# A change to a kernel

A Trainium2 kernel in raw Bass. Each change is traced through the code before it is run; then its result is given, and at the end why.

## The inputs

From the reference program:

~~~python
kernel_name = 'mk_macaron_d1_jaxref_r4_fe6fb5'
~~~

The reference program's inputs, by name, type and shape:

~~~text
L0_attn_u: float32 [2, 1024, 512]
L0_attn_W_in: float32 [2320, 512]
L0_attn_conv_w: float32 [1280, 1, 4]
L0_attn_conv_b: float32 [1280]
L0_attn_dt_bias: float32 [16]
L0_attn_A_log: float32 [16]
L0_attn_D: float32 [16]
L0_attn_norm_w: float32 [1024]
L0_attn_W_out: float32 [512, 1024]
L0_ffn_W_router: float32 [512, 8]
L0_ffn_We_gate: float32 [8, 512, 352]
L0_ffn_We_up: float32 [8, 512, 352]
L0_ffn_We_down: float32 [8, 352, 512]
L0_ffn_Ws_gate: float32 [512, 704]
L0_ffn_Ws_up: float32 [512, 704]
L0_ffn_Ws_down: float32 [704, 512]
~~~

## The kernel

This version passes the check below. Parts that the changes do not touch are left out, as marked.

~~~python
import concourse.bass as bass
from concourse import mybir
P = 128
D = 512
KD = D // P
TOK = 2048
NT = TOK // P
NB = 4
TB = NT // NB
BATCH = 2
BPB = NB // BATCH
TPB = NT // BATCH
# ... lines 13 to 31 left out
assert len(STEPS) == SLOTS and sorted(s + a for s, c in TILES for a in range(c)) == list(range(SLOTS))
LAST = [n for n, (j, a) in enumerate(STEPS) if a == TILES[j][1] - 1]
def pieces_at(n):
    j, a = STEPS[n]
    if j % 3 == 0:
        found = [(2, j), (0, j + 1)] if a == 0 else [(1, j + 1), (2, j + 1)]
    elif j % 3 == 1:
        found = [(0, j + 1), (1, j + 1)] if a == 0 else [(0, j + 2), (2, j + 1)]
    else:
        found = [(1, j + 1)]
    return [(piece, t) for piece, t in found if t]
FCH = [(0, 128), (128, 128), (256, 96)]
NF = len(FCH)
HEADS = 16
HD = 64
DI = HEADS * HD
KI = DI // P
NCH = 10
TAPS = 4
# ... lines 51 to 56 stand in the diff
DECAY_FLOOR = -120.0
MASKED = -30000.0
HALVES = [(0, 0), (0, 1), (1, 0)]
LOG1P = [1.0 / (2 * k + 1) for k in range(1, 9)]
PLAN = ("ffn", "mixer", "ffn")
class Chain:
    def __init__(self, eng, sem):
        self.eng, self.sem, self.count, self.turn = eng, sem, 0, 0
    def mark(self, ins):
        ins.then_inc(self.sem, 1)
        self.count += 1
    def join(self):
        self.eng.wait_ge(self.sem, self.turn + self.count)
    def step(self, ins):
        self.mark(ins)
        self.join()
    def enter(self, i, per_turn):
        self.turn, self.start, self.per_turn = i * per_turn, self.count, per_turn
    def leave(self, turns):
        assert self.count - self.start == self.per_turn, self.count - self.start
        self.count += (turns - 1) * self.per_turn
        self.turn = 0
def program(nc, x, w_router, w_gate, w_up, w_down, w_in, w_dt, conv, heads, norm_w, w_out, out):
    token_x = nc.dram_tensor("token_x", (TOK, D), mybir.dt.float32, kind="Internal").ap()
    routed_y = nc.dram_tensor("routed_y", (SLOTS * P, D), mybir.dt.float32, kind="Internal").ap()
    F, R, B16, U32 = mybir.dt.float32, mybir.dt.float32r, mybir.dt.bfloat16, mybir.dt.uint32
    F16 = mybir.dt.float16
    ACT, ALU, AX = mybir.ActivationFunctionType, mybir.AluOpType, mybir.AxisListType
    def sb(name, shape, dt=F):
        return nc.alloc_sbuf_tensor(name, shape, dt)
    def sem(name):
        return nc.alloc_semaphore(name)
    def each(ap, n):
        return ap.rearrange("p (a o) -> p a o", o=1).broadcast_to([P, ap.shape[1], n])
    def some(ap, n):
        return ap.rearrange("p (o a) -> p o a", o=1).broadcast_to([P, n, ap.shape[1]])
    X = sb("X", [P, NT, D])
    ident = sb("ident", [P, P])
# ... lines 95 to 113 left out
    r_sum = sb("r_sum", [P, NT, NE], B16)
    r_cnt = sb("r_cnt", [P, NE])
    r_end = sb("r_end", [P, 2, 2, 4 + NE])
    r_til = sb("r_til", [P, 2, 4 + NE])
    r_exp8 = sb("r_exp8", [P, 8, NE])
    r_pos = sb("r_pos", [P, TOPK * NT])
    slots = sb("slots", [P, TOPK * NT], U32)
    r_te = sb("r_te", [P, SLOTS])
    slot_e = sb("slot_e", [P, SLOTS], U32)
    stri_b = sb("stri_b", [P, P], B16)
    cw = sb("cw", [P, NCH, TAPS + 1])
    hp = sb("hp", [P, 3 * HEADS])
    nw = sb("nw", [P, KI])
    negA = sb("negA", [P, HEADS])
    tri = sb("tri", [P, P])
    tri_b = sb("tri_b", [P, P], B16)
# ... lines 130 to 135 stand in the diff
        def place(name, shape, dt=F):
            size = {F: 4, R: 4, U32: 4, B16: 2, F16: 2}[dt]
            for n in shape[1:]:
                size *= n
            t = nc.alloc_sbuf_tensor_at(name, shape, dt, offset=at[0])
            at[0] += (size + 63) // 64 * 64
            return t
        return place
    ff = placer(arena)
    g_lo, u_lo, d_lo = [None] * RING, [None] * RING, [None] * RING
    g_lo[0] = ff("g_lo0", [P, KD, FE], R)
    u_lo[0] = ff("u_lo0", [P, KD, FE], R)
    d_lo[0] = ff("d_lo0", [P, NF, D], R)
    for m in range(1, RING):
        g_lo[m] = ff(f"g_lo{m}", [P, KD, FE], R)
        u_lo[m] = ff(f"u_lo{m}", [P, KD, FE], R)
    g_hi = ff("g_hi", [P, 2, KD, FE], R)
    u_hi = ff("u_hi", [P, 2, KD, FE], R)
    d_hi = ff("d_hi", [P, 2, NF, D], R)
    for m in range(1, RING):
        d_lo[m] = ff(f"d_lo{m}", [P, NF, D], R)
# ... lines 157 to 160 left out
    gate = ff("gate", [P, 2, D])
    hT = ff("hT", [P, 2, NF, D], R)
    xn = ff("xn", [P, NT, D])
    xs0 = ff("xs0", [P, 2, KD, D], R)
    xs1 = ff("xs1", [P, 2, KD, D], R)
    xs = [xs0, xs1]
    xn_at, xs0_at, xs1_at = (t[:].tensor.manual_sbuf_range[0] for t in (xn, xs0, xs1))
# ... lines 168 to 174 left out
    tmpT = [nc.alloc_sbuf_tensor_at(f"tmpT{h}", [P, D], F, offset=hT_at + (h * NF + NF - 1) * D * 4) for h in range(2)]
    r_in = nc.alloc_sbuf_tensor_at("r_in", [P, SLOTS, NE], F, offset=r_idx[:].tensor.manual_sbuf_range[0])
    r_out = nc.alloc_sbuf_tensor_at("r_out", [P, SLOTS, NE], F, offset=r_a[:].tensor.manual_sbuf_range[0])
    assert r_out[:].tensor.manual_sbuf_range[1] <= r_idx[:].tensor.manual_sbuf_range[0]
    assert r_in[:].tensor.manual_sbuf_range[1] <= r_cmp[:].tensor.manual_sbuf_range[0]
    oh_lo = nc.alloc_sbuf_tensor_at("oh_lo", [P, OHB, OHN, P], F16, offset=r_a[:].tensor.manual_sbuf_range[0])
    oh_hi = nc.alloc_sbuf_tensor_at("oh_hi", [P, OHB, OHN, SLOTS], F16, offset=oh_lo[:].tensor.manual_sbuf_range[1])
    assert oh_hi[:].tensor.manual_sbuf_range[1] <= 229376
    XG = 6
    xg = nc.alloc_sbuf_tensor_at("xg", [P, XG, D], F, offset=xn_at)
    yg = nc.alloc_sbuf_tensor_at("yg", [P, 2, TOPK, D], F, offset=xn_at + 8 * D * 2)
    ys = nc.alloc_sbuf_tensor_at("ys", [P, 2, 2, D], F, offset=xs0_at)
    xgT = nc.alloc_sbuf_tensor_at("xgT", [P, 2, 2, KD, P], R, offset=xs0_at + 8 * D * 2)
    mx = placer(arena)
    NQ = TB * HEADS
    zs = mx("zs", [P, TB, DI])
    wo = mx("wo", [P, 2, KI, D], R)
    xc = mx("xc", [P, NCH, D])
    y = mx("y", [P, 2, DI])
    L = mx("L", [P, HEADS, P])
    GB = mx("GB", [P, 2 * P])
    Bt = GB[:, P:2 * P]
    xdt = mx("xdt", [P, DI])
    xw = mx("xw", [P, DI])
    xD = mx("xD", [P, DI])
    dtT = xD[0:HEADS, 0:D]
    ysq = mx("ysq", [P, DI], B16)
    d_x = mx("d_x", [P, NQ])
    d_e = mx("d_e", [P, NQ])
    d_z = mx("d_z", [P, NQ])
    d_q = mx("d_q", [P, NQ])
    d_p = mx("d_p", [P, NQ])
    dts = mx("dts", [P, NQ])
    d_a = mx("d_a", [P, NQ])
    ncs = mx("ncs", [P, NQ])
    w_raw = mx("w_raw", [P, 2, KD, WU])
    S = mx("S", [P, 2, DI])
    acc = mx("acc", [P, 2, D])
    xn_m = acc
    yT = mx("yT", [P, 2, KI, P], R)
    wdt_raw = mx("wdt_raw", [P, KD, HEADS])
    wdt = mx("wdt", [P, 2, KD, HEADS], R)
# ... lines 217 to 226 stand in the diff
    pre = mx_x("pre", [P, 2, TAPS - 1 + D])
    place_of = lambda t: t[:].tensor.manual_sbuf_range
# ... lines 229 to 235 stand in the diff
    s_x = [sem(f"s_x{b}") for b in range(NB)]
    s_const = sem("s_const")
    c_pool = sem("c_pool")
    c_dve = sem("c_dve")
    c_act = sem("c_act")
    s_ready = sem("s_ready")
    READY = 5
    s_iota = sem("s_iota")
    s_iota_cp = sem("s_iota_cp")
    s_bf = sem("s_bf")
    s_out = sem("s_out")
    l_var = sem("l_var")
    l_rstd = sem("l_rstd")
    l_xn = sem("l_xn")
    l_tp = sem("l_tp")
    l_hi = sem("l_hi")
# ... lines 252 to 302 left out
    m_wdt_lo = sem("m_wdt_lo")
    m_wo_n = sem("m_wo_n")
    m_wo_hi = sem("m_wo_hi")
    m_wo_lo0 = sem("m_wo_lo0")
    m_wo_lo1 = sem("m_wo_lo1")
    m_raw = [sem(f"m_raw{q}") for q in range(2)]
    m_whi = sem("m_whi")
    m_wlo = sem("m_wlo")
    m_cp = sem("m_cp")
    m_pre = sem("m_pre")
    m_conv = sem("m_conv")
    m_xc = sem("m_xc")
    m_dtT = sem("m_dtT")
    m_dtc = sem("m_dtc")
    m_dtp = sem("m_dtp")
    m_dx = sem("m_dx")
# ... lines 319 to 324 stand in the diff
    m_z = sem("m_z")
    m_B = sem("m_B")
    m_L = sem("m_L")
    m_G = sem("m_G")
    m_xt = sem("m_xt")
    m_Bt = sem("m_Bt")
    m_xdt = sem("m_xdt")
    m_xD = sem("m_xD")
    m_xw = sem("m_xw")
    m_C = sem("m_C")
    m_yc = sem("m_yc")
    m_yd = sem("m_yd")
    m_M = sem("m_M")
    m_D = sem("m_D")
    m_Sd = sem("m_Sd")
    m_S = sem("m_S")
# ... lines 341 to 369 left out
        def after(s, n, each_turn, unit=1):
            if n <= 0:
                return
            eng.wait_ge(s, (i * each_turn + n) * unit)
# ... lines 374 to 378 left out
    with block:
        @block.sync
        def _(sp):
# ... lines 382 to 384 left out
            for dst, src in ((wr, w_router), (cw, conv), (hp, heads), (nw, norm_w)):
                sp.dma_start(dst[:], src).then_inc(s_const, 16)
# ... lines 387 to 440 left out
            def mixer(k):
# ... lines 442 to 448 left out
                sp.dma_start(wdt_raw[:], w_dt).then_inc(m_wdt, 16)
# ... lines 450 to 476 left out
        def _(pool):
# ... lines 478 to 488 left out
            own.mark(pool.memset(by_di[:], 1.0 / DI))
            own.mark(pool.memset(ident[:], 0.0))
            own.mark(pool.memset(tri[:], 1.0))
            own.join()
            pool.affine_select(out=ident[:], in_=ident[:], compare_op=ALU.not_equal, fill=1.0, base=0,
# ... lines 494 to 497 left out
            def rsqrt_ln(tiles, signal):
                n = tiles.stop - tiles.start
                own.step(pool.tensor_tensor(rstd[:, tiles], rstd[:, tiles], eps[:].broadcast_to([P, n]), ALU.add))
                pool.tensor_tensor(rstd[:, tiles], rstd[:, tiles], mhalf[:, 0:n], ALU.pow).then_inc(signal, 1)
            def ffn(k):
                nf, nm = phase_counts(k)
                g0 = nf * SETS
                def weights(s):
                    for piece in range(2):
                        pool.wait_ge(f_whi[piece], g0 + s + 1)
                        pool.tensor_tensor(half_of(piece, 1, s), raw_at[piece][s % RING][:],
                                           half_of(piece, 0, s).bitcast(F), ALU.subtract)\
# ... lines 510 to 546 left out
            def mixer(k):
# ... lines 548 to 552 left out
                pool.tensor_tensor(w_hl[:, 0, 1], w_raw[:, 0], w_hl[:, 0, 0].bitcast(F), ALU.subtract).then_inc(m_wlo, 1)
                for piece in range(2):
                    pool.wait_ge(m_wo_hi, piece + 1)
                    pool.tensor_tensor(wo[:, 1, 2 * piece:2 * piece + 2], zs[:, piece].rearrange("p (k n) -> p k n", k=2),
                                       wo[:, 0, 2 * piece:2 * piece + 2].bitcast(F), ALU.subtract).then_inc(m_wo_lo0, 1)
                pool.wait_ge(g_add, nf * TOPK * NT)
                def turn(i):
                    after, settle = loop_waits(pool, i)
                    pool.tensor_tensor(S[:, 0], zero[:].broadcast_to([P, DI]), zero[:].broadcast_to([P, DI]), ALU.add)\
                        .then_inc(m_zero, 1)
                    def unit_lo(w):
                        after(m_whi, w + 1, BPB * NWU)
                        pool.tensor_tensor(w_hl[:, w % 2, 1], w_raw[:, w % 2], w_hl[:, w % 2, 0].bitcast(F),
                                           ALU.subtract).then_inc(m_wlo, 1)
# ... lines 567 to 572 left out
                    for j in range(BPB):
# ... lines 574 to 578 left out
                        for q in range(TB):
                            n = j * TB + q
                            hq = slice(q * HEADS, (q + 1) * HEADS)
# ... lines 582 to 592 left out
                            pool.tensor_tensor(xw[:].rearrange("p (h d) -> p h d", d=HD),
                                               xdt[:].rearrange("p (h d) -> p h d", d=HD),
                                               each(wd[:, hq], HD), ALU.mult).then_inc(m_xw, 1)
# ... lines 596 to 599 left out
                            pool.tensor_tensor(y[:, n % 2], y[:, n % 2], xD[:], ALU.add).then_inc(m_yd, 1)
# ... lines 601 to 604 left out
                    settle((m_C, TPB), (m_S, TPB), (m_conv, BPB * NCH), (m_D, TPB))
# ... lines 606 to 612 left out
        def _(act):
            act.wait_ge(s_const, 4 * 16)
            own = Chain(act, c_act)
            own.step(act.activation(negA[:], hp[:, HEADS:2 * HEADS], ACT.Exp))
            def split_hi(dst, src, signal):
                act.activation(dst, src, ACT.Copy).then_inc(signal, 1)
            def norm_w_out(chunks):
                act.wait_ge(m_wo_raw, 16)
                for c in chunks:
                    w = zs[:, c // 2, c % 2 * D:(c % 2 + 1) * D]
# ... lines 623 to 626 left out
            def ffn(k):
# ... lines 628 to 689 left out
                for job in range(SJ):
                    for c in range(NF):
# ... lines 692 to 697 left out
                        chunk(j0 + job, c, (job * NF + c) % 2, D, (f_dn, (nf * 2 * SJ + job) * TB) if job else None)
# ... lines 699 to 702 left out
                    if job == 0:
                        act.wait_ge(n_sh, nf + 1)
                        act.activation(r_b[:], r_a[:], ACT.Exp).then_inc(n_ex, 1)
# ... lines 706 to 721 left out
                for job in range(SJ):
                    v = (SJ + job) * NF + 1
                    for c in range(NF):
                        chunk(j0 + SJ + job, c, (v + c) % 2, D,
# ... lines 726 to 740 left out
            def mixer(k):
# ... lines 742 to 748 left out
                def turn(i):
                    after, settle = loop_waits(act, i)
                    def unit_hi(w):
                        after(m_raw[w % 2], w // 2 + 1, BPB * NWU // 2, unit=16)
                        if w >= 2:
                            jj, u = divmod(w - 2, NWU)
                            if u < 5:
                                after(m_cp, jj * NCH + 2 * u + 2, BPB * NCH)
# ... lines 757 to 759 left out
                    def conv_in(n, c):
                        b = bank[c % 2]
                        after(m_cp, n + 1, BPB * NCH)
                        after(m_conv, n - 1, BPB * NCH)
                        act.activation(pre[:, c % 2, TAPS - 1:], b[:], ACT.Copy)
                        after(m_xc, n - 1, BPB * NCH)
                        act.activation(acc[:, c % 2], b[:], ACT.Identity, bias=cw[:, c, TAPS:TAPS + 1],
                                       scale=cw[:, c, TAPS - 1:TAPS]).then_inc(m_pre, 1)
                    def conv_out(n, c):
                        after(m_conv, n + 1, BPB * NCH)
# ... lines 770 to 781 left out
                    for j in range(BPB):
                        for u in range(NWU):
                            w = j * NWU + u
                            unit_hi(w + 1)
                            if u < 5:
                                for c in (2 * u, 2 * u + 1):
                                    n = j * NCH + c
                                    conv_in(n, c)
                                    if c == 1:
                                        after(m_D, j * TB, TPB)
                                    if c >= 1:
                                        conv_out(n - 1, c - 1)
                                if u == 0 and j:
                                    y_hi(j * TB - 1)
                                    squares(j * TB - 1)
                                if u == 1:
                                    after(m_dtT, j + 1, BPB)
                                    after(m_yd, j * TB, TPB)
# ... lines 800 to 805 stand in the diff
                                    after(m_yg, j * TB, TPB)
                                for half in range(2):
                                    n = j * 8 + (u - 5) * 2 + half
                                    after(m_zp, n + 1, 8 * BPB)
# ... lines 810 to 818 stand in the diff
                        act.activation(ecs[:], cs, ACT.Exp)
                        act.activation(dec[:], tot, ACT.Exp)
                        act.activation(wd[:], d_p[:], ACT.Exp).then_inc(m_dec, 1)
                        for q in range(TB):
                            n = j * TB + q
                            for g in range(HG):
                                after(m_B, HG * n + g + 1, HG * TPB)
                                after(m_E, n, TPB)
                                for h in range(g * GH, (g + 1) * GH):
                                    ins = act.activation(L[:, h], bank[g % 2][:, (h % GH) * P:(h % GH + 1) * P], ACT.Exp,
                                                         bias=ncs[:, q * HEADS + h:q * HEADS + h + 1])
                                ins.then_inc(m_L, 1)
                                if g == 0:
                                    after(m_G, n + 1, TPB)
                                    after(m_D, n, TPB)
                                    after(m_M, HG * n, HG * TPB)
                                    act.activation(GB[:], bank[3][:, 0:2 * P], ACT.Copy).then_inc(m_Bt, 1)
# ... lines 836 to 843 left out
                    settle((m_zp, 8 * BPB), (m_conv, BPB * NCH), (m_xc, BPB * NCH),
# ... lines 845 to 847 left out
                split_hi(wdt[:, 0], wdt_raw[:], m_wdt_hi)
# ... lines 849 to 853 left out
        def _(dve):
# ... lines 855 to 865 left out
            def ln_scale(dst, xt, s):
                return dve.tensor_scalar(dst, xt, mv[:, s, 0:1], rstd[:, s:s + 1], ALU.subtract, ALU.mult)
            def lo_half(hl_lo, value, hl_hi, signal):
                dve.tensor_tensor(hl_lo, value, hl_hi.bitcast(F), ALU.subtract).then_inc(signal, 1)
            def ffn(k):
# ... lines 871 to 890 left out
                def shift_logits():
# ... lines 892 to 894 left out
                    dve.tensor_tensor(r_a[:], logits, each(r_1[:], NE), ALU.subtract).then_inc(n_sh, 1)
                def choose():
# ... lines 897 to 910 left out
                    own.step(dve.tensor_tensor(r_msk[:], some(iota[:, 0:NE], TOPK * NT),
                                               each(r_exp[:].rearrange("p s t -> p (s t)"), NE), ALU.is_equal))
                    dve.tensor_tensor(r_sum[:], r_msk[:, 0:NT], r_msk[:, NT:2 * NT], ALU.add).then_inc(n_msk, 1)
                def place_rows():
# ... lines 915 to 922 left out
                    own.step(dve.tensor_tensor(steps, each(r_cnt[:], NT), some(r_1[:], NE), ALU.is_gt))
# ... lines 924 to 941 left out
                    own.mark(dve.scalar_tensor_tensor(delta, odd_at, float(P), past, ALU.mult, ALU.subtract))
                    own.mark(dve.scalar_tensor_tensor(odd_slot, odd_at, 1.0, odds, ALU.add, ALU.mult))
                    own.mark(dve.tensor_tensor(r_top[:], r_a[:], some(limit, NT), ALU.is_ge))
                    own.mark(dve.tensor_tensor(r_b[:], r_a[:], some(base, NT), ALU.add))
                    own.join()
                    own.mark(dve.tensor_scalar(odd_slot, odd_slot, 1.0, None, ALU.subtract))
                    own.mark(dve.tensor_tensor(r_top[:], r_top[:], some(delta, NT), ALU.mult))
# ... lines 949 to 962 left out
                    own.mark(dve.tensor_tensor(mine, each(iota[:, 0:SLOTS], NE), some(lower, SLOTS), ALU.is_ge))
                    own.mark(dve.tensor_tensor(other, each(iota[:, 0:SLOTS], NE), some(upper, SLOTS), ALU.is_ge))
                    own.join()
                    own.step(dve.tensor_tensor(mine, mine, other, ALU.subtract))
                    own.step(dve.tensor_tensor(other, each(iota[:, 0:SLOTS], NE), some(odd_slot, SLOTS), ALU.is_equal))
                    own.step(dve.tensor_tensor(mine, mine, other, ALU.add))
                    own.step(dve.tensor_tensor(mine, mine, some(iota[:, 0:NE], SLOTS), ALU.mult))
# ... lines 970 to 992 left out
                def down_lo(s):
                    fw, raw, hi, lo = FE - 2 * P, raw_at[2][s % RING][:], half_of(2, 0, s), half_of(2, 1, s)
                    dve.wait_ge(f_whi[2], g0 + s + 1)
                    dve.tensor_tensor(lo[:, 0:2], raw[:, 0:2], hi[:, 0:2].bitcast(F), ALU.subtract)
# ... lines 997 to 1040 left out
                if k == 0:
                    dve.wait_ge(s_iota, 1)
                    own.step(dve.tensor_scalar(iota[:], bank[0][:, 0:P], 1.0, None, ALU.subtract))
                    own.step(dve.scalar_tensor_tensor(token[:], iota[:, 0:NT], float(P), bank[0][:, P:P + NT], ALU.mult, ALU.add))
                    own.step(dve.tensor_scalar(token[:], token[:], 1.0, None, ALU.subtract))
# ... lines 1046 to 1053 left out
                for job in range(SJ):
                    for c in range(NF):
# ... lines 1056 to 1064 left out
                        chunk(j0 + job, c, (job * NF + c) % 2, D)
# ... lines 1066 to 1091 left out
                for job in range(SJ):
                    v = (SJ + job) * NF + 1
                    to_mixer = job == SJ - 1 and PLAN[k + 1:k + 2] == ("mixer",)
                    for c in range(NF):
                        chunk(j0 + SJ + job, c, (v + c) % 2, D)
# ... lines 1097 to 1116 left out
            def mixer(k):
                nf, nm = phase_counts(k)
                wait_residual(dve, k)
                def turn(i):
# ... lines 1121 to 1135 left out
                    for j in range(BPB):
                        def conv(c):
                            n = j * NCH + c
                            after(m_pre, n + 1, BPB * NCH)
                            own.mark(dve.tensor_copy(pre[:, c % 2, 0:TAPS - 1],
                                                     halo[:, c] if j else zero[:].broadcast_to([P, TAPS - 1])))
                            if j < BPB - 1:
                                own.mark(dve.tensor_copy(halo[:, c], pre[:, c % 2, D:D + TAPS - 1]))
                            own.join()
                            for tap in range(TAPS - 1):
                                ins = dve.scalar_tensor_tensor(acc[:, c % 2], pre[:, c % 2, tap:tap + D],
                                                               cw[:, c, tap:tap + 1], acc[:, c % 2], ALU.mult, ALU.add)
                                if tap < TAPS - 2:
                                    own.step(ins)
                            ins.then_inc(m_conv, 1)
                        def softplus():
                            three = lambda t: t[:].rearrange("p (q h) -> p q h", h=HEADS)
                            after(m_dtp, j + 1, BPB)
                            own.step(dve.tensor_tensor(three(d_x), bank[2][:, 0:NQ].rearrange("p (q h) -> p q h", h=HEADS),
                                                       some(hp[:, 0:HEADS], TB), ALU.add))
                            own.step(dve.tensor_scalar(d_q[:], d_x[:], -1.0, None, ALU.mult))
                            dve.tensor_tensor(d_z[:], d_x[:], d_q[:], ALU.min).then_inc(m_dx, 1)
                        def log1p():
                            three = lambda t: t[:].rearrange("p (q h) -> p q h", h=HEADS)
                            after(m_de, j + 1, BPB)
                            own.step(dve.tensor_scalar(d_q[:], d_e[:], 2.0, None, ALU.add))
                            own.step(dve.reciprocal(d_p[:], d_q[:]))
                            own.step(dve.tensor_tensor(d_z[:], d_e[:], d_p[:], ALU.mult))
                            own.step(dve.tensor_tensor(d_q[:], d_z[:], d_z[:], ALU.mult))
                            own.step(dve.tensor_scalar(d_p[:], d_q[:], LOG1P[-1], None, ALU.mult))
                            for c in reversed(LOG1P[:-1]):
                                own.step(dve.scalar_tensor_tensor(d_p[:], d_p[:], c, d_q[:], ALU.add, ALU.mult))
                            own.step(dve.scalar_tensor_tensor(d_p[:], d_p[:], 1.0, d_z[:], ALU.add, ALU.mult))
                            own.step(dve.tensor_scalar(d_x[:], d_x[:], 0.0, None, ALU.max))
# ... lines 1170 to 1180 stand in the diff
                                y_lo(j * TB - 1)
                            if j and c == 3:
                                residual(j * TB - 1)
# ... lines 1184 to 1189 stand in the diff
                        for q in range(TB):
                            n = j * TB + q
                            hq = slice(q * HEADS, (q + 1) * HEADS)
                            HB = HEADS // 2
                            nxt = i * TPB + (n + TB)
                            if j == BPB - 1:
                                nxt = dve.snap(nxt % NT)
                            x_next = X[:, bass.ds(nxt, 1), :].rearrange("p o n -> p (o n)")
                            ln_stats([x_next], [q], l_var)
                            for half in range(2):
                                hs = slice(half * DI // 2, (half + 1) * DI // 2)
                                after(m_xt, 2 * n + half + 1, 2 * TPB)
                                if half == 0:
                                    after(m_xw, n, TPB)
                                    after(m_E, n, TPB)
                                ins = dve.tensor_tensor(heads_of(xdt[:, hs]), heads_of(bank[4 + half][:]),
                                                        each(dts[:, q * HEADS + half * HB:q * HEADS + (half + 1) * HB], HD),
# ... lines 1207 to 1213 left out
                            for half in range(2):
                                hs = slice(half * DI // 2, (half + 1) * DI // 2)
                                ins = dve.tensor_tensor(heads_of(xD[:, hs]), heads_of(bank[4 + half][:]),
                                                        each(hp[:, 2 * HEADS + half * HB:2 * HEADS + (half + 1) * HB], HD),
# ... lines 1218 to 1225 left out
                            for g in range(HG):
                                after(m_L, HG * n + g + 1, HG * TPB)
                                dve.tensor_tensor(L[:, g * GH:(g + 1) * GH], L[:, g * GH:(g + 1) * GH],
                                                  some(GB[:, 0:P], GH), ALU.mult).then_inc(m_M, 1)
# ... lines 1230 to 1235 left out
                            for half in range(2):
                                hs = slice(half * DI // 2, (half + 1) * DI // 2)
                                ins = dve.tensor_tensor(heads_of(y[:, n % 2, hs]), heads_of(bank[6 + half][:]),
                                                        each(ecs[:, q * HEADS + half * HB:q * HEADS + (half + 1) * HB], HD),
# ... lines 1240 to 1248 left out
                            new = S[:, (n + 1) % 2]
                            own.mark(dve.tensor_tensor(new[:, 0:DI // 2], new[:, 0:DI // 2], bank[4][:], ALU.add))
                            dve.tensor_tensor(new[:, DI // 2:DI], new[:, DI // 2:DI], bank[5][:], ALU.add).then_inc(m_S, 1)
                            after(m_E, n + 1, TPB)
                            after(m_yd, n + 1, TPB)
                            own.mark(dve.tensor_tensor(y[:, n % 2, 0:DI // 2], y[:, n % 2, 0:DI // 2], bank[6][:],
                                                       ALU.add))
                            dve.tensor_tensor(y[:, n % 2, DI // 2:DI], y[:, n % 2, DI // 2:DI], bank[7][:], ALU.add)\
                                .then_inc(m_yi, 1)
                    y_lo(TPB - 1)
                    residual(TPB - 1)
                    settle((m_xw, TPB), (m_yd, TPB), (m_E, TPB), (m_F, 2 * TPB), (m_sq, TPB), (m_out, TPB),
                           (m_yg, TPB), (l_tp, TPB))
                for piece in range(2, 4):
                    dve.wait_ge(m_wo_hi, piece + 1)
                    lo_half(wo[:, 1, 2 * piece:2 * piece + 2], zs[:, piece].rearrange("p (k n) -> p k n", k=2),
# ... lines 1265 to 1271 stand in the diff
                own.leave(BATCH)
            dve.wait_ge(s_ready, READY)
# ... lines 1274 to 1279 stand in the diff
                (ffn if what == "ffn" else mixer)(k)
        @block.tensor
        def _(pe):
            pe.wait_ge(s_ready, READY)
            pe.wait_ge(s_bf, 1)
            pe.wait_ge(s_const, 64)
            pe.matmul(bank[0][:, 0:P], ones_b[:], tri_b[:], start=True, stop=True)
            pe.matmul(bank[0][:, P:P + NT], tri_b[:], ones_b[:, 0:NT], start=True, stop=True).then_inc(s_iota, 1)
            def ffn(k):
                nf, nm = phase_counts(k)
                g0, j0 = nf * SETS, nf * JOBS
                wait_residual(pe, k)
                def transpose(bk, src, signal):
                    for c in range(KD):
                        ins = pe.transpose(bank[bk][:, c * P:(c + 1) * P], src[:, c * P:(c + 1) * P], ident[:])
                    ins.then_inc(signal, 1)
# ... lines 1296 to 1313 left out
                def ranks():
# ... lines 1315 to 1318 left out
                    for t in range(NT - 1):
                        pe.matmul(bank[1][:, (t + 1) * NE:NT * NE].rearrange("p (t e) -> p t e", e=NE), ones_b[:],
                                  some(r_sum[:, t], NT - 1 - t), start=False, stop=(t == NT - 2))
                    for t in range(NT):
                        ins = pe.matmul(bank[1][:, NT * NE:NT * NE + NE], ones_b[:], r_sum[:, t],
                                        start=(t == 0), stop=(t == NT - 1))
                    ins.then_inc(n_rank, 1)
                def gate_up(job, c, par, s, x_of, width, beside=None):
# ... lines 1327 to 1329 left out
                    for part, dst in enumerate((bank[par], bank[2 + par])):
                        n = 0
                        for kc in range(KD):
                            for hw, hx in HALVES:
                                ins = pe.matmul(dst[0:fw, 0:width], half_of(part, hw, s)[:, kc, f0:f0 + fw], x_of(hx, kc),
# ... lines 1335 to 1364 left out
                def project(n, dst, piece, signal):
# ... lines 1366 to 1369 left out
                    for kc in range(KD):
                        for hx, hw in HALVES:
                            ins = pe.matmul(dst[:, 0:FE], xgT[:, n % 2, hx, kc], half_of(piece, hw, NS + j)[:, kc],
# ... lines 1373 to 1375 left out
                def hidden_features(n):
                    pe.wait_ge(e_h, s0 + n + 1)
                    for c, (f0, fw) in enumerate(FCH):
                        ins = pe.transpose(bank[HT][0:fw, c * P:(c + 1) * P], gate[:, n % 2, f0:f0 + fw], ident[:])
# ... lines 1380 to 1402 left out
                for job in range(SJ):
# ... lines 1404 to 1413 left out
                    for c in range(NF):
                        gate_up(j0 + job, c, (job * NF + c) % 2, half, x_of, D,
# ... lines 1416 to 1451 left out
                for job in range(SJ):
# ... lines 1453 to 1469 left out
                    for c in range(NF):
                        gate_up(j0 + SJ + job, c, (v + c) % 2, s, x_of, D,
# ... lines 1472 to 1490 left out
            def mixer(k):
                def turn(i):
                    after, settle = loop_waits(pe, i)
                    def y_features(n):
                        after(m_yg, n + 1, TPB)
                        for half in range(2):
                            for c in range(4):
                                ins = pe.transpose(bank[6 + half][:, c * P:(c + 1) * P],
                                                   y[:, n % 2, (4 * half + c) * P:(4 * half + c + 1) * P], ident[:])
                            ins.then_inc(m_F, 1)
                    def project(n):
                        if n % TB == 0:
                            pe.wait_ge(m_wo_lo0, 2)
                            pe.wait_ge(m_wo_lo1, 2)
                            after(m_dec, n // TB + 1, BPB)
                        after(m_res, n, TPB)
                        m = 0
                        for half in range(2):
                            after(m_ylo, 2 * n + half + 1, 2 * TPB)
                            for c in range(4 * half, 4 * half + 4):
                                for hy, hw in HALVES:
                                    ins = pe.matmul(bank[2][:], yT[:, hy, c], wo[:, hw, c],
                                                    start=(m == 0), stop=(m == 3 * KI - 1))
# ... lines 1514 to 1519 stand in the diff
                            after(m_wlo, w + 1, BPB * NWU)
                            wt = w_hl[:, w % 2]
                            if u < 5:
                                for c in (2 * u, 2 * u + 1):
                                    n = j * NCH + c
                                    if c < 2:
                                        after(m_L, HG * j * TB, HG * TPB)
                                        after(m_pre, j * NCH, BPB * NCH)
                                    else:
                                        after(m_pre, n - 1, BPB * NCH)
                                    m = 0
                                    for kc in range(KD):
                                        for hw, hx in HALVES:
                                            ins = pe.matmul(bank[c % 2][:], wt[:, hw, kc, (c % 2) * P:(c % 2 + 1) * P],
                                                            xb[:, hx, kc], start=(m == 0), stop=(m == 3 * KD - 1))
                                            m += 1
                                    ins.then_inc(m_cp, 1)
                                if u == 0 and j:
                                    y_features(j * TB - 1)
                                if u == 1 and j:
                                    project(j * TB - 1)
                                if u == 1:
                                    pe.wait_ge(m_wdt_lo, 1)
                                    for m, (kc, (hw, hx)) in enumerate([(c, h) for c in range(KD) for h in HALVES]):
                                        ins = pe.matmul(bank[3][0:HEADS, :], wdt[:, hw, kc], xb[:, hx, kc],
                                                        start=(m == 0), stop=(m == 3 * KD - 1))
                                    ins.then_inc(m_dtT, 1)
                                if u == 2:
                                    after(m_dtc, j + 1, BPB)
                                    after(m_res, j * TB, TPB)
                                    for q in range(TB):
                                        ins = pe.matmul(bank[2][:, q * HEADS:(q + 1) * HEADS], dtT[:, q * P:(q + 1) * P],
# ... lines 1552 to 1557 stand in the diff
                                        wait_residual(pe, k)
                                        after(m_ylo, 2 * j * TB, 2 * TPB)
                                        after(m_yi, j * TB, TPB)
                                    else:
                                        after(m_z, n - 1, 8 * BPB)
                                    for q in (2 * half, 2 * half + 1):
                                        m = 0
                                        for kc in range(KD):
                                            for hx, hw in HALVES:
                                                ins = pe.matmul(bank[6 + half][:, (q % 2) * WU:(q % 2 + 1) * WU],
                                                                xb[:, hx, kc, q * P:(q + 1) * P], wt[:, hw, kc],
# ... lines 1569 to 1594 stand in the diff
                            tt = slice(q * P, (q + 1) * P)
                            decays(n, q, 0)
                            decays(n, q, 1)
                            if q == 0:
                                after(m_xc, (j + 1) * NCH, BPB * NCH)
                            after(m_Bt, n, TPB)
                            after(m_dtc, j + 1, BPB)
                            pe.wait_ge(l_lo, i * TPB + (n + TB))
                            pe.matmul(bank[3][:, 0:P], xc[:, 0, tt], xc[:, 1, tt], start=True, stop=True)
                            pe.transpose(bank[3][:, P:2 * P], xc[:, 0, tt], ident[:]).then_inc(m_G, 1)
                            after(m_S, n, TPB)
                            for half in range(2):
                                for c in range(4):
                                    ins = pe.transpose(bank[4 + half][:, c * P:(c + 1) * P],
                                                       xc[:, 2 + 4 * half + c, tt], ident[:])
                                ins.then_inc(m_xt, 1)
# ... lines 1611 to 1627 left out
                            for c in range(KD):
                                ins = pe.transpose(bank[3][:, c * P:(c + 1) * P], xn_m[:, q % 2, c * P:(c + 1) * P],
                                                   ident[:])
# ... lines 1631 to 1638 left out
                            for g in range(HG):
                                after(m_M, HG * n + g + 1, HG * TPB)
                                for h in range(g * GH, (g + 1) * GH):
# ... lines 1642 to 1646 left out
                    settle((m_S, TPB), (m_L, HG * TPB), (m_pre, BPB * NCH), (m_res, TPB), (m_ylo, 2 * TPB),
# ... lines 1648 to 1652 left out
def arrange(inputs):
# ... lines 1654 to 1658 left out
    def experts(routed, shared):
        half = shared.shape[1] // NS
        return np.concatenate([routed, shared.reshape(D, NS, half).transpose(1, 0, 2)])
    x = a["L0_attn_u"].reshape(NT, P, D).transpose(1, 0, 2)
    w_in = a["L0_attn_W_in"].T
    units = np.concatenate([w_in[:, 2 * DI:2 * DI + 2 * P], w_in[:, DI:2 * DI], w_in[:, :DI]], axis=1)
    units = by_rows(units.reshape(D, NWU, WU).transpose(1, 0, 2))
    taps = np.concatenate([a["L0_attn_conv_w"].reshape(-1, TAPS), a["L0_attn_conv_b"][:, None]], axis=1)
    taps = np.concatenate([taps[DI:], taps[:DI]]).reshape(NCH, P, TAPS + 1).transpose(1, 0, 2)
    heads = np.concatenate([a["L0_attn_dt_bias"], a["L0_attn_A_log"], a["L0_attn_D"]])
    w_out = by_rows(a["L0_attn_W_out"].T)
    return {
# ... lines 1671 to 1674 left out
        "w_down": np.concatenate([a["L0_ffn_We_down"], a["L0_ffn_Ws_down"].reshape(NS, FE, D)]),
        "w_in": units,
        "w_dt": by_rows(w_in[:, 2 * DI + 2 * P:]),
        "conv": taps,
        "heads": np.broadcast_to(heads, (P, heads.size)),
        "norm_w": a["L0_attn_norm_w"].reshape(KI, P).T,
        "w_out": w_out.reshape(P, 4, 2, D).transpose(1, 0, 2, 3),
    }
def kernel(**inputs):
# ... lines 1684 to 1692 left out
    out = nc.dram_tensor("out", (P, NT, D), mybir.dt.float32, kind="ExternalOutput").ap()
    program(nc, *args, out)
    got = run_bass_kernel_spmd(nc, [arrays], core_ids=[0]).results[0]["out"]
    return got.transpose(1, 0, 2).reshape(BATCH, TOK // BATCH, D)
~~~

## The check

Each version is built for the chip and then run in the instruction-level simulator with its race detector on. The run must end, and the outputs must be finite and agree with the reference within bounds. A version can fail by a data race, a semaphore race, a deadlock, NaN or inf, wrong values, a read of memory that it has not written, or a refusal by the build. The simulator fills memory that was never written with NaN and refuses most reads of bytes that still belong to an earlier tile. The race detector takes semaphore waits and drains, with what follows from them, as order. Queue order serves between TensorE's matmuls and transposes, except in the row-tile case below; on another engine it does not order a compute instruction's write after an earlier compute instruction's read, whatever the distance. It also counts as data races, when nothing orders them, two engines on one PSUM bank and 32-partition quadrant, reads included; two matmuls from different row tiles of one tiling mode into one bank and quadrant; and two Pool instructions in which different Q7 cores both read or both write the same 16 partitions, the cores being counted from each operand's start partition. A wait on an engine's compute instruction covers its earlier compute instructions. Most reads of SBUF or PSUM bytes last written under another tensor's name are refused, padding included.

## Change 1, to the kernel above

~~~diff
--- before.py
+++ after.py
@@ -51,6 +51,9 @@
 WU = 256
 NWU = 9
 HG = 4
+PARTS = 3
+ROWS = 32
+CS_UNIT = 8
 GH = HEADS // HG
 EPS = 1e-5
 ROUTE = 0.5
@@ -130,6 +133,7 @@
     ones_b = sb("ones_b", [P, P], B16)
     ident_b = sb("ident_b", [P, P], B16)
     mask_b = sb("mask_b", [P, P], B16)
+    head_row = sb("head_row", [PARTS * ROWS, HEADS], B16)
     arena = nc.sbuf_base
     def placer(start):
         at = [(start + 63) // 64 * 64]
@@ -217,10 +221,12 @@
     halo = mx("halo", [P, NCH, TAPS - 1])
     ssq = mx("ssq", [P, 2])
     rs = mx("rs", [P, 2])
-    aparts = mx("aparts", [P, 3, NQ], B16)
+    aparts = mx("aparts", [P, PARTS, NQ + ROWS - HEADS], B16)
     ecs = mx("ecs", [P, NQ])
     dec = mx("dec", [P, NQ])
     wd = mx("wd", [P, NQ])
+    cs_rows = mx("cs_rows", [PARTS * ROWS, D], B16)
+    cs_left = xD[0:PARTS * ROWS, DI - D:DI]
     xb = xs0
     mx_x = placer(xs1_at)
     w_hl = mx_x("w_hl", [P, 2, 2, KD, WU], R)
@@ -229,7 +235,7 @@
     assert place_of(zs)[1] <= place_of(d_lo[0])[1] and place_of(wo)[1] <= place_of(u_hi)[1]
     assert place_of(w_raw)[0] == place_of(xg)[0] and place_of(w_raw)[1] <= place_of(yg)[0]
     assert place_of(acc)[0] >= place_of(yg)[1] and place_of(xgT)[1] <= xs1_at
-    assert place_of(wdt_raw)[0] >= xn_at + 3 * TB * D * 4 and place_of(wd)[1] <= xs0_at
+    assert place_of(wdt_raw)[0] >= xn_at + 3 * TB * D * 4 and place_of(cs_rows)[1] <= xs0_at
     assert place_of(g_lo[0])[1] <= place_of(zs)[0] + 2 * DI * 4 and place_of(u_lo[0])[1] <= place_of(zs)[0] + 3 * DI * 4
     assert place_of(w_hl) == place_of(xs1)
     bank = [nc.alloc_psum_tensor(f"bank{i}", [P, 512], F) for i in range(8)]
@@ -319,6 +325,8 @@
     m_de = sem("m_de")
     m_ap = sem("m_ap")
     m_cs = sem("m_cs")
+    m_csT = sem("m_csT")
+    m_rows = sem("m_rows")
     m_ncs = sem("m_ncs")
     m_dec = sem("m_dec")
     m_zp = sem("m_zp")
@@ -800,6 +808,8 @@
                                     act.activation(dtT, bank[3][0:HEADS, :], ACT.Copy).then_inc(m_dtc, 1)
                             else:
                                 if u == 5:
+                                    after(m_dx, j + 1, BPB)
+                                    act.activation(d_e[:], d_z[:], ACT.Exp).then_inc(m_de, 1)
                                     conv_out(j * NCH + NCH - 1, NCH - 1)
                                     act.wait_ge(m_wo_lo0, 2)
                                     act.wait_ge(m_wo_lo1, 2)
@@ -810,9 +820,6 @@
                                     act.activation(zs[:, 2 * half:2 * half + 2, (u - 5) * WU:(u - 4) * WU],
                                                    bank[6 + half][:].rearrange("p (q n) -> p q n", q=2),
                                                    ACT.Silu).then_inc(m_z, 1)
-                                if u == 6:
-                                    after(m_dx, j + 1, BPB)
-                                    act.activation(d_e[:], d_z[:], ACT.Exp).then_inc(m_de, 1)
                         after(m_cs, j + 1, BPB)
                         after(m_ncs, j + 1, BPB)
                         cs, tot = bank[2][:, NQ:2 * NQ], bank[2][:, 2 * NQ:3 * NQ]
@@ -1170,11 +1177,20 @@
                             own.step(dve.scalar_tensor_tensor(dts[:], d_p[:], 2.0, d_x[:], ALU.mult, ALU.add))
                             own.step(dve.tensor_tensor(three(d_a), three(dts), some(negA[:], TB), ALU.mult))
                             own.step(dve.tensor_scalar(d_a[:], d_a[:], -1.0, DECAY_FLOOR, ALU.mult, ALU.max))
-                            own.step(dve.tensor_copy(aparts[:, 0], d_a[:]))
-                            own.step(dve.tensor_tensor(d_q[:], d_a[:], aparts[:, 0], ALU.subtract))
-                            own.step(dve.tensor_copy(aparts[:, 1], d_q[:]))
-                            own.step(dve.tensor_tensor(d_a[:], d_q[:], aparts[:, 1], ALU.subtract))
-                            dve.tensor_copy(aparts[:, 2], d_a[:]).then_inc(m_ap, 1)
+                            own.step(dve.tensor_copy(aparts[:, 0, 0:NQ], d_a[:]))
+                            own.step(dve.tensor_tensor(d_q[:], d_a[:], aparts[:, 0, 0:NQ], ALU.subtract))
+                            own.step(dve.tensor_copy(aparts[:, 1, 0:NQ], d_q[:]))
+                            own.step(dve.tensor_tensor(d_a[:], d_q[:], aparts[:, 1, 0:NQ], ALU.subtract))
+                            dve.tensor_copy(aparts[:, 2, 0:NQ], d_a[:]).then_inc(m_ap, 1)
+                        def sums_by_row():
+                            third = lambda t, p: t[p * ROWS:(p + 1) * ROWS]
+                            after(m_csT, j + 1, BPB)
+                            own.step(dve.tensor_copy(cs_rows[:], bank[5][0:PARTS * ROWS, :]))
+                            own.step(dve.tensor_tensor(cs_left, bank[5][0:PARTS * ROWS, :], cs_rows[:], ALU.subtract))
+                            own.mark(dve.tensor_copy(third(cs_rows, 1), third(cs_left, 1)))
+                            own.step(dve.tensor_copy(third(cs_rows, 2), third(cs_left, 2)))
+                            own.step(dve.tensor_tensor(third(cs_left, 2), third(cs_left, 2), third(cs_rows, 2), ALU.subtract))
+                            dve.tensor_copy(third(cs_rows, 2), third(cs_left, 2)).then_inc(m_rows, 1)
                         for c in range(NCH):
                             conv(c)
                             if j and c == 0:
@@ -1184,6 +1200,7 @@
                             if c == NCH - 3:
                                 softplus()
                         log1p()
+                        sums_by_row()
                         after(m_cs, j + 1, BPB)
                         own.step(dve.tensor_scalar(ncs[:], bank[2][:, NQ:2 * NQ], -1.0, None, ALU.mult))
                         dve.tensor_tensor(d_p[:], bank[2][:, 2 * NQ:3 * NQ], ncs[:], ALU.add).then_inc(m_ncs, 1)
@@ -1265,7 +1282,8 @@
                             wo[:, 0, 2 * piece:2 * piece + 2], m_wo_lo1)
                 dve.wait_ge(m_wdt_hi, 1)
                 lo_half(wdt[:, 1], wdt_raw[:], wdt[:, 0], m_wdt_lo)
-                own_steps = 2 * TB + NCH * (TAPS - 2) + 2 + 21 + 1 + TB * 5
+                dve.memset(aparts[:, :, NQ:], 0.0)
+                own_steps = 2 * TB + NCH * (TAPS - 2) + 2 + 21 + 5 + 1 + TB * 5
                 with dve.Fori(0, BATCH) as i:
                     own.enter(i, BPB * own_steps + NCH * (2 * BPB - 1))
                     turn(i)
@@ -1274,6 +1292,9 @@
             own.mark(dve.tensor_copy(tri_b[:], tri[:]))
             own.mark(dve.tensor_copy(ident_b[:], ident[:]))
             own.mark(dve.memset(ones_b[:], 1.0))
+            for p in range(PARTS):
+                own.mark(dve.tensor_copy(head_row[p * ROWS:(p + 1) * ROWS],
+                                         ident[p * ROWS:(p + 1) * ROWS, p * ROWS:p * ROWS + HEADS]))
             own.mark(dve.tensor_tensor(stri_b[:], tri[:], ident[:], ALU.subtract))
             dve.tensor_scalar(mask_b[:], tri[:], 1.0, -MASKED, ALU.subtract, ALU.mult).then_inc(s_bf, 1)
             for k, what in enumerate(PLAN):
@@ -1514,6 +1535,19 @@
                                     m += 1
                         ins.then_inc(m_out, 1)
                     for j in range(BPB):
+                        def decay_sums():
+                            after(m_ap, j + 1, BPB)
+                            for q in range(TB):
+                                for p in range(PARTS):
+                                    ins = pe.matmul(bank[5][0:PARTS * ROWS, q * P:(q + 1) * P],
+                                                    some(aparts[:, p, q * HEADS:q * HEADS + ROWS], PARTS), tri_b[:],
+                                                    start=(p == 0), stop=(p == PARTS - 1))
+                            ins.then_inc(m_csT, 1)
+                            for dst, mat in ((1, tri_b), (2, ones_b)):
+                                for p in range(PARTS):
+                                    ins = pe.matmul(bank[2][:, dst * NQ:(dst + 1) * NQ], mat[:], aparts[:, p, 0:NQ],
+                                                    start=(p == 0), stop=(p == PARTS - 1))
+                            ins.then_inc(m_cs, 1)
                         pe.wait_ge(l_lo, i * TPB + (j + 1) * TB)
                         for u in range(NWU):
                             w = j * NWU + u
@@ -1552,6 +1586,8 @@
                                                         ident[0:HEADS, 0:HEADS], start=True, stop=True)
                                     ins.then_inc(m_dtp, 1)
                             else:
+                                if u == CS_UNIT:
+                                    decay_sums()
                                 for half in range(2):
                                     n = j * 8 + (u - 5) * 2 + half
                                     if u == 5:
@@ -1569,26 +1605,20 @@
                                                                 start=(m == 0), stop=(m == 3 * KD - 1))
                                                 m += 1
                                     ins.then_inc(m_zp, 1)
-                        after(m_ap, j + 1, BPB)
-                        for dst, mat in ((1, tri_b), (2, ones_b)):
-                            for p in range(3):
-                                ins = pe.matmul(bank[2][:, dst * NQ:(dst + 1) * NQ], mat[:], aparts[:, p],
-                                                start=(p == 0), stop=(p == 2))
-                        ins.then_inc(m_cs, 1)
                         def decays(n, q, g):
                             if q == 0 and g < 2:
                                 after(m_pre, (j + 1) * NCH, BPB * NCH)
+                                after(m_rows, j + 1, BPB)
                             else:
                                 after(m_L, HG * n + g - 1, HG * TPB)
                             dst = bank[g % 2]
                             pe.matmul(dst[:].rearrange("p (h t) -> p h t", h=GH), ident_b[:], some(mask_b[:], GH),
                                       start=True, stop=False)
                             for h in range(GH):
-                                col = q * HEADS + g * GH + h
-                                for p in range(3):
-                                    ins = pe.matmul(dst[:, h * P:(h + 1) * P],
-                                                    aparts[:, p, col:col + 1].broadcast_to([P, P]), tri_b[:],
-                                                    start=False, stop=(h == GH - 1 and p == 2))
+                                head = g * GH + h
+                                ins = pe.matmul(dst[:, h * P:(h + 1) * P],
+                                                head_row[:, head:head + 1].broadcast_to([PARTS * ROWS, P]),
+                                                cs_rows[:, q * P:(q + 1) * P], start=False, stop=(h == GH - 1))
                             ins.then_inc(m_B, 1)
                         for q in range(TB):
                             n = j * TB + q
~~~

### Trace

1. The hunks in diff order.
 - Constants `PARTS=3`, `ROWS=32`, `CS_UNIT=8`.
 - New `head_row` [96,16] bf16 ahead of the arena.
 - `aparts` grows to [P,3,80]; new `cs_rows` [96,512] bf16; `cs_left` is xD[0:96,512:1024]; the placement assert now uses `cs_rows`.
 - Semaphores `m_csT`, `m_rows`.
 - ACT: the `d_e` Exp moves from u==6 to the head of u==5.
 - DVE: `aparts` slices, `sums_by_row`, a memset of the padding, `own_steps` +5, `head_row` copies.
 - PE: `decay_sums` at u==8 writes banks 5 and 2; the block after the u loop goes; `decays` uses one K=96 matmul per head and waits on `m_rows`.

2. Space. From `w_raw` at xn_at: w_raw 8192, S 8192, acc 4096, yT 8192 put `wdt_raw` at xn_at+28672, above the asserted 24576. Then wdt_raw 256, wdt 512, halo 128 (120 rounded), ssq 64, rs 64, aparts 512 (480 rounded), ecs, dec and wd 768, cs_rows 1024: 3328. The end is xn_at+32000, and xs0_at is xn_at+32768. The new assert holds with 768 bytes left. `head_row` needs 32 bytes per partition; the arena total depends on left-out lines and cannot be formed, and the growth is at most one 64-byte step beyond padding.

3. Values in `head_row`. For p=1 it copies ident[32:64, 32:48], so rows 32..47 hold the identity and rows 48..63 zeros; p=0 and p=2 are alike. All 96 rows are written. Starts are 0, 32 and 64 on both sides. The last init instruction raises `s_bf`, PE waits on it, and it covers the earlier copies.

4. `decay_sums`. For q=0 the stationary operand is aparts columns 0..31, three times: M=96. For q=3 it is columns 48..79 of 80. Are 64..79 written? `dve.memset(aparts[:, :, NQ:], 0.0)` precedes the loop under the same name, and m_ap covers it. Rows 16..31 of each third carry the next q's heads or zeros, finite, and meet zero rows of `head_row`. Output [96,128] at columns q*128 fills 512 columns, one bank. Each q starts with start=True; this clears bits, not the data of finished q groups. So bank[5][h,t] is the sum over s of a[s,h]*tri[s,t], three copies.

5. Is the stationary operand [P,3,32] with a step of 0 legal? Its partition comes from dim 0 and later dims are element steps. The code already uses a zero-step stationary operand in 2-D and a `some(...)` moving operand in 3-D. The Trainium skill describes operands as step/num pairs of up to four dims and a 3-D weight pattern for DoubleRow. The hardware form is legal; how the builder checks the shape is not printed, so a small risk stays.

6. `sums_by_row`. The first copy gives hi on 96 rows; left = cs - hi. Rows 32..63 take bf16(left), the middle part. Rows 64..95 take the same, left is reduced by it, and the last copy puts the low part there. Summed by `head_row`, hi+mid+lo equals cs to about 24 bits. The old matmuls made the same sum against tri_b, so sign and time axis agree with `ncs` as bias. The subtraction has one PSUM input and one SBUF input, both starting at partition 0; later ones start together at 64.

7. Its dependencies. Each read follows a joined step; the marked third-1 copy touches other partitions and is joined by the next step. Five marks occur (copy, subtract, mark, step, step), the last instruction going to m_rows: +5 matches `own_steps`, so `leave` holds.

8. `cs_left` against other users of xD. Pool reads xD for m_yd; DVE runs `after(m_yd, n + 1, TPB)` at each q's end, and `settle` has (m_yd, TPB) for the turn boundary. The final copy reads cs_left unjoined and DVE later writes xD: does anything order that? `own.step(... ncs ...)` comes next and joins a later DVE instruction, which covers it. dtT lies in columns 0..511, disjoint.

9. Bank 5. Before `decay_sums` DVE last read it at the S add of the previous q, or, for the first call, in the ffn; `after(m_ap, j + 1)` waits on a later DVE instruction. ACT's ffn readers come before m_de, which feeds m_ap. After it PE next writes bank 5 in the m_xt transposes, and decays(n,0,0) has first waited for m_rows, later than both bank reads. Between them PE writes banks 6 and 7.

10. Bank 2, columns 64..191, is now written before the u==8 projections. DVE's softplus read precedes m_ap; ACT's reads for the last batch precede its d_e Exp, hence m_de, hence m_ap. Closed by `after(m_ap, ...)`.

11. Overwrites of the reused rows. For j=1, DVE writes cs_rows after m_csT=2, a PE increment after every j=0 decay matmul. Turn 1 waits 1*2+1=3, same argument. The j=1 aparts copies follow DVE's `after(m_E, n + 1)`, long past the j=0 decay_sums.

12. The first writes over ffn data. The memset touches xn tile 14, where `wdt_raw` was loaded; DVE has waited m_wdt_hi, raised by ACT after that DMA. cs_rows begins at 30976, in tile 15 (from 30720), where the old `wd` already reached; its writer waits for PE's m_csT. SP's wait before the load is left out.

13. Deadlock. ACT at u==5 waits m_dx=j+1. DVE does softplus between conv(7) and conv(8), and ACT already needed conv(8) for conv_out at u==4, so it is met. Then DVE conv(9), log1p with m_de, m_ap. PE reaches u==8 needing m_z from ACT, which needs conv(9) and nothing after log1p. PE raises m_csT, DVE raises m_rows, PE continues; ACT waits m_cs and m_ncs only after u==8. For j=0 and j=1 no cycle appears.

14. `decays`. m_pre still guards banks 0 and 1; the mask matmul sets all 512 columns, and four start=False matmuls add 128 columns each. K=96 starts at partition 0, already used by the 96-wide chunk. The removed block's only wait, m_ap, stands in `decay_sums`, whose matmuls precede on PE.

15. No fault follows from the printed lines. The riskiest new access is bank 5 shared by decay sums and DVE, closed by `after(m_rows, j + 1, BPB)`; next come the 3-D stationary operand and the unseen arena total. The forecast is a pass.

Verdict before the run: it passes the check (chance of passing: 83 in 100).

### Result

The version was refused by the build.

~~~text
AssertionError: matmul: the stationary operand (lhsT) lowers to [[240, 128], [0, 3], [1, 32]], which must be a [K, M] pattern with exactly one free dimension (got 3 dims including the partition dim); slice or rearrange lhsT so its free dims merge (the compiler back end: "RHS AP can only have one free dimension")
  line 1682, in _: (ffn if what == "ffn" else mixer)(k)
  line 1680, in mixer: turn(i)
  line 1590, in turn: decay_sums()
  line 1542, in decay_sums: ins = pe.matmul(bank[5][0:PARTS * ROWS, q * P:(q + 1) * P],
~~~

## Trying a fix

The build refuses the stationary operand of the `bank[5]` matmul in `decay_sums`. `aparts` is [P, 3, 80], so a partition steps 3 * 80 = 240 elements; `some(aparts[:, p, q * HEADS:q * HEADS + ROWS], PARTS)` adds a zero-step dim of 3 before the 32 columns. That is [[240, 128], [0, 3], [1, 32]]: steps 0 and 1 cannot merge, and only one free dim is allowed. Step 5 called this form legal; the change's `some(...)` set it off. The three copies must still reach rows 0, 32 and 64. Storing them would need 3 * 4 * 96 * 2 = 2304 bytes against 512 for `aparts` plus 768 free. Separate 32-column matmuls into the three quadrants need no space. The stationary operand in `decays`, `head_row[:, head:head + 1].broadcast_to(...)`, has one free dim.

~~~diff
--- before.py
+++ after.py
@@ -1539,8 +1539,9 @@
                             after(m_ap, j + 1, BPB)
                             for q in range(TB):
-                                for p in range(PARTS):
-                                    ins = pe.matmul(bank[5][0:PARTS * ROWS, q * P:(q + 1) * P],
-                                                    some(aparts[:, p, q * HEADS:q * HEADS + ROWS], PARTS), tri_b[:],
-                                                    start=(p == 0), stop=(p == PARTS - 1))
+                                for r in range(PARTS):
+                                    for p in range(PARTS):
+                                        ins = pe.matmul(bank[5][r * ROWS:(r + 1) * ROWS, q * P:(q + 1) * P],
+                                                        aparts[:, p, q * HEADS:q * HEADS + ROWS], tri_b[:],
+                                                        start=(p == 0), stop=(p == PARTS - 1))
                             ins.then_inc(m_csT, 1)
                             for dst, mat in ((1, tri_b), (2, ones_b)):
~~~

Each stationary operand is now [K, 32] with one free dim of step 1. Outputs start at partitions 0, 32 and 64, which are column tiles of one row tile, so queue order serves. Each `start` clears bits only in its own quadrant, where the earlier groups are finished. The last matmul still raises `m_csT` once and covers the others. The remaining risks are the builder's choice of column tile from the output's start and a fault that the refusal hid. Chance of passing: 83 in 100.

The patched version passed the check.

The run confirms that the 32-row matmuls build and pass together with the rest of change 1; the patched version was not run on a chip. The patch cures the fault and keeps the change's plan, but 12 matmuls per call into `bank[5]` become 36. "Storing them would need" 2304 bytes holds for one block per `q`: a block of 32 columns holds the heads of two, and 3 * 2 * 96 * 2 = 1152 bytes would fit. In that layout the second `q` of a block would need other slices or another `head_row`, whose rows 16..31 of each third are zero.

## Why change 1 failed

The rule that decides the case comes from the message: the stationary operand of a matmul must be a [K, M] pattern with one free dimension. Before the change `decays` kept to it, because `aparts[:, p, col:col + 1].broadcast_to([P, P])` has a single free pair. Its views with more free dimensions, such as `some(mask_b[:], GH)`, were moving operands.

On a chip. The build refuses this version, so no program exists and nothing reaches a chip.

The trace in hindsight. Step 5 asked the right question and closed it wrongly. From "The code already uses a zero-step stationary operand in 2-D and a `some(...)` moving operand in 3-D" it went on to "The hardware form is legal". Neither case covers a stationary operand with two free dimensions: the 2-D one has the single free pair [0, 128], and `some(mask_b[:], GH)` and `some(r_sum[:, t], NT - 1 - t)` are moving operands. The DoubleRow pattern it leaned on belongs to an explicit fp8 `perf_mode`, which this bf16 matmul does not set.

Writing the pattern out would have shown the construct to be new, since no stationary operand printed in the passing kernel has that form; the rule itself had to be known. The byte sums of step 2 and the step count of step 7 recount correctly, and the patched version keeps both. Step 15 ranked this operand second, behind the bank 5 sharing, which the passing run did not fault.

To carry over. When a change puts a broadcast or rearranged view into the stationary slot of a matmul, write out its [step, count] pairs and check that the free dimensions merge into one; a 3-D moving operand elsewhere is no precedent.
